# A change to a kernel

A Trainium2 kernel in raw Bass. Each change is traced through the code before it is run; then its result is given, and at the end why.

## The inputs

From the reference program:

~~~python
kernel_name = 'mk_conv_preact_d4_conv_nchw128_r2_cf0417'
~~~

The reference program's inputs, by name, type and shape:

~~~text
x: float32 [4, 64, 128, 128]
L0_conv_gn_w: float32 [64]
L0_conv_gn_b: float32 [64]
L0_conv_w1: float32 [64, 64]
L0_conv_b1: float32 [64]
L0_conv_w2: float32 [64, 64]
L0_conv_b2: float32 [64]
L1_conv_w_d: float32 [64, 64, 9]
L1_conv_b_d: float32 [64]
L1_conv_w_u: float32 [64, 64, 9]
L1_conv_b_u: float32 [64]
L1_conv_w_r: float32 [64, 64, 9]
L1_conv_b_r: float32 [64]
L1_conv_w_l: float32 [64, 64, 9]
L1_conv_b_l: float32 [64]
L2_conv_kernel_td: float32 [64, 1, 9, 64]
L2_conv_kernel_dt: float32 [64, 1, 9, 64]
L2_conv_kernel_lr: float32 [64, 1, 9, 64]
L2_conv_kernel_rl: float32 [64, 1, 9, 64]
L3_conv_qkv_w: float32 [192, 64]
L3_conv_qkv_b: float32 [192]
L3_conv_o1_w: float32 [64, 64]
L3_conv_o1_b: float32 [64]
L3_conv_o2_w: float32 [64, 64]
L3_conv_o2_b: float32 [64]
L3_conv_kln_w: float32 [8, 1, 8]
L3_conv_kln_b: float32 [8, 1, 8]
L3_conv_vln_w: float32 [8, 1, 8]
L3_conv_vln_b: float32 [8, 1, 8]
~~~

## The kernel

This version passes the check below. Parts that the changes do not touch are left out, as marked.

~~~python
import math
import numpy as np
import concourse.bass as bass
from concourse import mybir
from contextlib import ExitStack
def build_program(nc, D, out):
    F32, F32R = mybir.dt.float32, mybir.dt.float32r
    ALU, ACT, AX = mybir.AluOpType, mybir.ActivationFunctionType, mybir.AxisListType
    B, C, H, W = 4, 64, 128, 128
    P = 2 * C
    HALF = W // 2
    ROW = B * HALF
    PAIRS = H // 2
    TAPS2 = 5
    PADDED = HALF + 4
    EDGE = 2
    TAP_ORDER = (2, 1, 3, 0, 4)
    CR = 8
    CHUNKS = H // CR
    NT = CR * HALF
    WH = HALF // 2
    RING_ROWS = 64
    BIG, LOW = 32, 16
    UNITS = CHUNKS + H // LOW
    ADDS = CHUNKS + B * (H // LOW)
    SQ_PAIRS = 3
    SQS = B * (UNITS - SQ_PAIRS)
    WARM_STATS, WARM_BLOCK, WARM_SWEEP, WARM_TURN = 4, 5, 8, 16
    EPS = 1e-5
    HEADS, HD = 8, 8
    HU = HD - 1
    KVN = 2 * HEADS * HU
    PARTS = NT // P
    KV_COLS = PARTS * KVN
    GROUPS = 2 * PARTS * 2 * HEADS
    KV_TILES = B * CHUNKS
    KV_BANKS, KV_SLOTS = 3, 4
    GRAM_LAG, SCALE_LAG = 4, 2
    N_PIX = H * W
    sweeps = []
    for layer in (0, 1):
        sweeps += [(layer, "H", False), (layer, "H", True), (layer, "W", False), (layer, "W", True)]
    NS = len(sweeps)
    ctx = ExitStack()
    with ctx:
        def sb(name, shape, dt=F32):
            return ctx.enter_context(nc.sbuf_tensor(name, shape, dt))
        def sem(name):
            return ctx.enter_context(nc.semaphore(name))
        state = sb("state", [P, H, 2, B, WH])
        state_b = state[:].rearrange("p (hp s) g b w -> p hp s g b w", s=2)
        half_rows = state[:].rearrange("p h g b w -> p (h g) b w")
        res = sb("res", [P, RING_ROWS, B, WH])
        x_row = [[sb(f"x_row{c}{k}", [P, 2, PADDED]) for k in range(2)] for c in range(2)]
        biased_row = sb("biased_row", [P, 2, B, HALF])
        turn_ring = sb("turn_ring", [P, 2, 2, 2, B, WH])
        w_taps = sb("w_taps", [P, 2, TAPS2, P])
        sweep_bias = sb("sweep_bias", [P, NS])
        sweep_nbias = sb("sweep_nbias", [P, NS])
        gmats = sb("gmats", [P, 2, P])
        vecs = sb("vecs", [P, 6])
        stats = sb("stats", [P, B, CHUNKS, 6])
        sums = sb("sums", [P, 2, B, UNITS])
        minus_shift = sb("minus_shift", [P, B])
        mv = sb("mv", [P, B, 2])
        gn_mean = sb("gn_mean", [P, B])
        gn_var = sb("gn_var", [P, B])
        gn_a = sb("gn_a", [P, B])
        gn_c = sb("gn_c", [P, B])
        gn_t = sb("gn_t", [P, 4, B])
        a1 = sb("a1", [P, B])
        cb = sb("cb", [P, B])
        aff = sb("aff", [P, 2, B])
        eps_t = sb("eps_t", [P, 1])
        ffn1_w = sb("ffn1_w", [P, P])
        ffn2_w = sb("ffn2_w", [P, 2, P])
        ffn1_s = sb("ffn1_s", [P, B, P])
        ffn1_b = sb("ffn1_b", [P, B])
        ring = [0, res[:].rearrange("p r b w -> p (r b w)")]
        def in_ring(n):
            ring[0] += n
            assert ring[0] <= RING_ROWS * B * WH
            return ring[1][:, ring[0] - n:ring[0]]
        gram_kv = in_ring(KV_SLOTS * 2 * NT).rearrange("p (k u v h e) -> p k u v h e", k=KV_SLOTS, u=2 * PARTS, v=2, h=HEADS)
        hid = gram_kv.rearrange("p k u v h e -> p (k u v h e)")[:, 0:B * NT].rearrange("p (b n) -> p b n", b=B)
        sq = in_ring(2 * 2 * KV_COLS).rearrange("p (k n) -> p k n", k=2)
        ssum = in_ring(KV_SLOTS * GROUPS).rearrange("p (k n) -> p k n", k=KV_SLOTS)
        sdev = in_ring(KV_SLOTS * GROUPS).rearrange("p (k n) -> p k n", k=KV_SLOTS)
# ... lines 89 to 114 left out
        BANK = 512
        pair = [ctx.enter_context(nc.psum_tensor(f"banks{2 * i}_{2 * i + 1}", [P, 2 * BANK], F32)) for i in range(4)]
        bank = [pair[i // 2][:, (i % 2) * BANK:(i % 2 + 1) * BANK] for i in range(8)]
# ... lines 118 to 124 left out
        root_ready = sem("root_ready")
        dve_link = sem("dve_link")
        coefs_ready = sem("coefs_ready")
        ffn_up_done = sem("ffn_up_done")
        hidden_ready = sem("hidden_ready")
        x_scaled = sem("x_scaled")
        x_scaled_by_pool = sem("x_scaled_by_pool")
        ffn_down_done = sem("ffn_down_done")
        ffn_added = sem("ffn_added")
        row_ready = [sem(f"row_ready{c}") for c in range(2)]
        row_stored = [sem(f"row_stored{c}") for c in range(2)]
        conv_done = [sem(f"conv_done{c}") for c in range(2)]
        biased_row_ready = sem("biased_row_ready")
        taps_loaded = [sem(f"taps_loaded{k}") for k in range(2)]
        pair_turned = [sem(f"pair_turned{k}") for k in range(2)]
        resid_stored = sem("resid_stored")
        chunk_stored = [sem(f"chunk_stored{j}") for j in range(CHUNKS)]
        upper_loaded = [sem(f"upper_loaded{k}") for k in range(RING_ROWS // BIG)]
        lower_loaded = [sem(f"lower_loaded{k}") for k in range(RING_ROWS // LOW)]
        resid_added = sem("resid_added")
        shift_ready = sem("shift_ready")
        squares_summed = sem("squares_summed")
        halves_crossed = [sem(f"halves_crossed{j}") for j in range(CHUNKS)]
        out_stored = sem("out_stored")
        weights_folded = sem("weights_folded")
        bias_products_done = sem("bias_products_done")
        bias_rounded = sem("bias_rounded")
        bias_ready = sem("bias_ready")
        kv_done = sem("kv_done")
        kv_squared = sem("kv_squared")
        kv_copied = sem("kv_copied")
        group_sums_ready = sem("group_sums_ready")
        deviation_ready = sem("deviation_ready")
        tails_ready = sem("tails_ready")
        scale_product_ready = sem("scale_product_ready")
        inverse_ready = sem("inverse_ready")
        v_scaled = sem("v_scaled")
        gram_done = sem("gram_done")
        gram_copied = sem("gram_copied")
        pool_link = sem("pool_link")
# ... lines 165 to 167 left out
        def squares_before(u):
            return CHUNKS + ((u + 1) // 2 if u < 2 * SQ_PAIRS else u - SQ_PAIRS)
        STEPS = H - 1
        def hbase(n):
            return sum(STEPS + (0 if rev else 1) for _, _, rev in sweeps[:n])
        def row_count(n):
            return sum(STEPS + (0 if (m % 4 == 3) else 1) for m in range(n))
        def row_of(rev, i, k):
            return (H - 1 - k) - 2 * i if rev else 2 * i + k
        def tile_of(j, b):
            return half_rows[:, bass.ts(j, 2 * CR), b, :]
        def by_halves(ap):
            return ap.rearrange("p b (g w) -> p g b w", g=2)
        def cells(n, images, i, k, g):
            _, along, rev = sweeps[n]
            if along == "H":
                return state[:, row_of(rev, i, k), :, images, :]
            s = (1 - k) if rev else k
            w = (HALF - 1 - g * WH) - i if rev else i - g * WH if g else i
            return state_b[:, :, s, g, images, w].rearrange("p h b -> p b h")
        def half_of(q, b):
            at = (q + b) % 2
            return slice(at * C, (at + 1) * C)
        def halves(n, i):
            return 1 - i // WH if sweeps[n][2] else i // WH
        def as_cells(n, ap):
            return by_halves(ap) if sweeps[n][1] == "H" else ap
        def slot(n, k):
            return (k + 1) % 2 if sweeps[n][2] else k
        @block.sync
        def _(sp):
            for j in range(CHUNKS):
                sp.dma_start(state[:, j * CR:(j + 1) * CR, :, :, :].rearrange("p r g b w -> p r (g b w)"),
                             D["x"][:, j * CR:(j + 1) * CR, :]).then_inc(x_loaded[j], 16)
            def store_residual_a(j):
                for q in range(2):
                    for r in range(2):
                        src = state[q * C:(q + 1) * C, :, :, :, :].rearrange(
                            "c (j hp r) g b w -> c j hp r (g b w)", r=2, hp=CR // 2)[:, j, :, r, :]
                        dst = resid.rearrange("(j hp) (r c) s n -> j r c s hp n", hp=CR // 2, r=2)[j, r, :, q, :, :]
                        sp.dma_start(dst, src).then_inc(resid_stored, 16)
            with sp.Fori(0, CHUNKS) as j:
                sp.wait_ge(ffn_added, j * B + B)
                store_residual_a(j)
            for layer in (0, 1):
# ... lines 213 to 216 left out
                def turn(m, k):
                    hp = m * -2 + (PAIRS - 1 - k)
                    for s in range(2):
                        for q in range(2):
                            sp.dma_start(state_b[q * C:(q + 1) * C, hp, s, :, :, :],
                                         turn_ring[s * C:(s + 1) * C, k, q, :, :, :]).then_inc(pair_turned[k], 16)
# ... lines 223 to 236 left out
                def load_residual(row, rows, g, done):
                    at = row % RING_ROWS
                    for s in range(2):
                        sp.dma_start(res[:, at:at + rows, :, :].rearrange("p (hp s) b w -> p hp s (b w)", s=2)[:, :, s, :],
                                     resid.rearrange("hp p s n -> p hp s n")
                                     [:, row // 2:(row + rows) // 2, s, g * B * WH:(g + 1) * B * WH]).then_inc(done, 16)
                for u in range(H // BIG):
                    if u >= RING_ROWS // BIG:
                        sp.wait_ge(resid_added, layer * ADDS + (u - RING_ROWS // BIG + 1) * BIG // CR)
                    load_residual(u * BIG, BIG, 1, upper_loaded[u % (RING_ROWS // BIG)])
                for u in range(H // LOW):
                    if u < RING_ROWS // LOW:
                        sp.wait_ge(resid_added, layer * ADDS + (H - RING_ROWS + (u + 1) * LOW) // CR)
                    else:
                        sp.wait_ge(resid_added, layer * ADDS + CHUNKS + B * (u - RING_ROWS // LOW + 1))
                    load_residual(u * LOW, LOW, 0, lower_loaded[u % (RING_ROWS // LOW)])
                if layer == 0:
                    def cross(j):
                        sp.wait_ge(chunk_stored[j], 16)
                        sp.wait_ge(squares_summed, B * squares_before(j * CR // LOW + 1))
                        for q in range(2):
                            sp.dma_start(state_b[q * C:(q + 1) * C, j * CR // 2:(j + 1) * CR // 2, 1 - q, :, :, :]
                                         .rearrange("c hp g b w -> c hp (g b w)"),
                                         resid.rearrange("hp (r c) s n -> r c hp s n", r=2)
                                         [1 - q, :, j * CR // 2:(j + 1) * CR // 2, q, :]).then_inc(halves_crossed[j], 16)
                    for j in range(CHUNKS):
                        low = j * CR // LOW
# ... lines 264 to 272 left out
            with sp.Fori(0, CHUNKS) as j:
                sp.wait_ge(ffn_added, j * B + (B * CHUNKS + B))
                sp.dma_start(out[:, bass.ts(j, CR * ROW)], state[:].rearrange("p (j r) g b w -> p j (r g b w)", r=CR)[:, j, :]
                             ).then_inc(out_stored, 16)
            sp.wait_ge(out_stored, 16 * CHUNKS)
        @block.gpsimd
        def _(pool):
# ... lines 280 to 283 left out
            for c in range(2):
                for k in range(2):
                    nc.gpsimd.memset(x_row[c][k][:], 0.0).then_inc(memory_set, 1)
            nc.gpsimd.memset(sums[:], 0.0).then_inc(memory_set, 1)
            nc.gpsimd.memset(plain[:], 0.0).then_inc(memory_set, 1)
            nc.gpsimd.memset(picks[:].bitcast(F32), 0.0).then_inc(memory_set, 1)
# ... lines 290 to 296 left out
            pool_steps = [0]
            def pool_done(ins):
                pool_steps[0] += 1
                ins.then_inc(pool_link, 1)
                pool.wait_ge(pool_link, pool_steps[0])
            def helmert_basis():
                pool.wait_ge(block3_consts_loaded, 16 * 14)
                pool_done(nc.gpsimd.tensor_copy(prefix[:, :, :, 1], plain[:, :, :, 0]))
                for k in range(2, HD):
                    pool_done(nc.gpsimd.tensor_tensor(prefix[:, :, :, k], prefix[:, :, :, k - 1], plain[:, :, :, k - 1], ALU.add))
                for k in range(1, HD):
                    u = helmert[:, :, :, k - 1]
                    norm = 1.0 / math.sqrt(k * (k + 1))
                    pool_done(nc.gpsimd.tensor_scalar(u, plain[:, :, :, k], -k * norm, None, ALU.mult))
                    pool_done(nc.gpsimd.tensor_scalar(prefix[:, :, :, k], prefix[:, :, :, k], norm, None, ALU.mult))
                    last = nc.gpsimd.tensor_tensor(u, u, prefix[:, :, :, k], ALU.add)
                last.then_inc(basis_ready, 1)
            def tails(n):
                slot_ = n % KV_SLOTS
                pool.wait_ge(deviation_ready, n + 1)
                if n >= KV_SLOTS:
                    pool.wait_ge(gram_done, n - KV_SLOTS + 1)
                tail = gram_kv[:, slot_, :, :, :, HU]
                nc.gpsimd.tensor_scalar(tail, sdev[:, slot_, :].rearrange("p (u v h) -> p u v h", v=2, h=HEADS),
                                        EPS, None, ALU.add).then_inc(tails_ready, 1)
                pool.wait_ge(tails_ready, n + 1)
                nc.gpsimd.tensor_tensor(dprod[:, slot_, :].rearrange("p (u h) -> p u h", h=HEADS),
                                        tail[:, :, 0, :], tail[:, :, 1, :], ALU.mult).then_inc(scale_product_ready, 1)
            def scale_x(layer):
                base = B * CHUNKS * layer
                pool.wait_ge(coefs_ready, 5 if layer else 1)
                for j in range(CHUNKS):
                    for b in range(1, B):
                        pool.wait_ge(ffn_up_done, base + j * B + b + 1)
                        xs = half_rows[:, j * 2 * CR:(j + 1) * 2 * CR, b, :]
                        nc.gpsimd.tensor_scalar(xs, xs, a1[:, b:b + 1], cb[:, b:b + 1], ALU.mult,
                                                ALU.add).then_inc(x_scaled_by_pool, 1)
            scale_x(0)
            helmert_basis()
            for n in range(KV_TILES):
                tails(n)
            scale_x(1)
        @block.scalar
        def _(act):
            act.wait_ge(memory_set, 19)
            for dst, src in ((gmats[:], D["gmats"].rearrange("g p q -> p g q")), (vecs[:], D["vecs"]), (sweep_bias[:], D["sbias"])):
                act.dma_start(dst, src).then_inc(consts_loaded, 16)
            for q in range(2):
                blk = slice(q * C, (q + 1) * C)
                act.dma_start(ffn1_w[blk, blk], D["w1t"]).then_inc(consts_loaded, 16)
                act.dma_start(ffn2_w[blk, 0, blk], D["w2t"]).then_inc(consts_loaded, 16)
# ... lines 348 to 356 left out
            def load_taps(n):
                if n >= 2:
                    act.wait_ge(conv_done[1], STEPS * (n - 1))
                for q in range(2):
                    for r in range(2):
                        taps = [(s, 2 * s + q - r) for s in range(TAPS2) if 0 <= 2 * s + q - r <= 8]
                        s0, t0, cnt = taps[0][0], taps[0][1], len(taps)
                        act.dma_start(w_taps[q * C:(q + 1) * C, n % 2, s0:s0 + cnt, r * C:(r + 1) * C],
                                      D["taps"][n, :, t0:t0 + 2 * cnt - 1:2, :]).then_inc(taps_loaded[n % 2], 16)
            load_taps(0)
            def root(k):
                act.wait_ge(variance_ready, k)
                nc.scalar.activation(gn_t[:, 1, :], gn_var[:], ACT.Sqrt, bias=eps_t[:]).then_inc(root_ready, 1)
            root(1)
            root(2)
            def ffn(layer, func):
                base = B * CHUNKS * layer
                act.wait_ge(coefs_ready, 5 if layer else 1)
                def tile(j, b):
                    t = j * B + (b + base)
                    act.wait_ge(ffn_up_done, t + 1)
                    nc.scalar.activation(hid[:, b, :], bank[b], func, bias=ffn1_b[:, b:b + 1]).then_inc(hidden_ready, 1)
                with act.Fori(0, CHUNKS) as j:
                    tile(j, 0)
                    tile(j, 1)
                    xs = tile_of(j, 0)
                    nc.scalar.activation(xs, xs, ACT.Identity, scale=a1[:, 0:1], bias=cb[:, 0:1]).then_inc(x_scaled, 1)
                    tile(j, 2)
                    tile(j, 3)
            ffn(0, ACT.Relu)
            def rows(n):
                layer, along, rev = sweeps[n]
                first, start = n % 4 == 0, row_count(n)
                if n + 1 < NS and n % 4 != 2:
                    load_taps(n + 1)
                if first:
                    root(3 + layer)
                    act.wait_ge(coefs_ready, 2 + layer)
                    if layer == 0:
                        act.wait_ge(resid_stored, 16 * 4 * CHUNKS)
                    else:
                        act.wait_ge(halves_crossed[0], 32)
                if n % 4 == 2:
                    for k in range(2):
                        act.wait_ge(pair_turned[k], 64 * (PAIRS // 2) * (layer + 1))
                elif n % 4 != 0:
                    act.wait_ge(row_stored[0], STEPS * n)
                    act.wait_ge(row_stored[1], STEPS * n)
                def row(i, k, g):
                    if first:
                        for b in range(B):
                            src = state[:, row_of(rev, i, k), :, b, :]
                            last = nc.scalar.activation(biased_row[:, k, b, :].rearrange("p (g w) -> p g w", g=2), src,
                                                        ACT.Identity, scale=gn_a[:, b:b + 1], bias=aff[:, 0, b:b + 1])
                        last.then_inc(biased_row_ready, 1)
                        return
                    nc.scalar.activation(as_cells(n, biased_row[:, k, :, :]), cells(n, slice(0, B), i, k, g), ACT.Identity,
                                         bias=sweep_bias[:, n:n + 1]).then_inc(biased_row_ready, 1)
                if first:
                    for b in range(B):
# ... lines 417 to 426 left out
                def next_row(i, k, g=0):
                    for c in range(2):
                        act.wait_ge(row_ready[c], i * 2 + (hbase(n) + k - 2 + (0 if rev else 1)))
                        if not isinstance(i, int) or STEPS * n + k:
                            act.wait_ge(row_stored[c], i * 2 + (STEPS * n + k - 2))
                    row(i, k, g)
                if n == 0:
                    next_row(1, 0)
                    next_row(1, 1)
                if n == 4:
                    for j in range(CHUNKS):
                        if j:
                            act.wait_ge(halves_crossed[j], 32)
                        with act.Fori(max(j * CR // 2, 1), (j + 1) * CR // 2) as i:
                            for k in range(2):
                                next_row(i, k)
                elif n % 4 == 3:
                    first_m = PAIRS // 4 + 1
                    for start, stop in ((1, WH), (WH, 2 * first_m)):
                        with act.Fori(start, stop) as i:
                            for k in range(2):
                                next_row(i, k, halves(n, start))
                    act.wait_ge(shift_ready, layer + 1)
                    def rows_and_squares(m):
                        for t in range(B):
                            next_row(m * 2 + t // 2, t % 2, 0)
                            if t == 0:
                                act.wait_ge(resid_added, m + (layer * ADDS - first_m + 1))
                            square(layer, m - first_m, t, m * B + (layer * SQS - B * first_m))
                    rows_and_squares(first_m)
                    with act.Fori(first_m + 1, PAIRS // 2) as m:
                        rows_and_squares(m)
                else:
                    for start, stop in ((2 if n == 0 else 1, WH), (WH, PAIRS)):
                        with act.Fori(start, stop) as i:
                            for k in range(2):
                                next_row(i, k, halves(n, start))
            def square(layer, j, b, before):
                if not (isinstance(before, int) and before == 0):
                    act.wait_ge(squares_summed, before + (b - B + 1))
                nc.scalar.activation(bank[4 + b][:, 0:CR * WH].rearrange("p (r w) -> p r w", r=CR),
                                     state[:, bass.ts(j, CR), 1, b, :], ACT.Square, bias=minus_shift[:, b:b + 1],
                                     accum_out=sums[:, 1, b, bass.ds(j, 1)]).then_inc(squares_summed, 1)
            def last_squares(layer):
                j = CHUNKS - 1
                act.wait_ge(resid_added, layer * ADDS + j + 1)
                for b in range(B):
                    square(layer, j, b, layer * SQS + B * j)
                count = B * (layer * (UNITS - SQ_PAIRS) + CHUNKS)
                for u, units in [(2 * m, 2) for m in range(SQ_PAIRS)] + [(m, 1) for m in range(2 * SQ_PAIRS, H // LOW)]:
                    at, rows_, unit = u * LOW, units * LOW, CHUNKS + u
                    for b in range(B):
                        act.wait_ge(resid_added, layer * ADDS + CHUNKS + B * (u + units - 1) + b + 1)
                        act.wait_ge(squares_summed, count - 1)
                        nc.scalar.activation(pair[2 + b % 2][:, 0:rows_ * WH].rearrange("p (r w) -> p r w", r=rows_),
                                             state[:, at:at + rows_, 0, b, :], ACT.Square, bias=minus_shift[:, b:b + 1],
                                             accum_out=sums[:, 1, b, unit:unit + 1]).then_inc(squares_summed, 1)
                        count += 1
            for n in range(4):
# ... lines 486 to 493 left out
            def kv_banks(n):
                return pair[n % KV_BANKS][:].rearrange("p (q n) -> p q n", q=2)[:, :, 0:KV_COLS]
            def kv_square(n):
                act.wait_ge(kv_done, n + 1)
                if n >= 2:
                    act.wait_ge(group_sums_ready, n - 1)
                nc.scalar.activation(sq[:, n % 2, :].rearrange("p (q n) -> p q n", q=2), kv_banks(n), ACT.Square).then_inc(kv_squared, 1)
            def kv_root(n):
                act.wait_ge(group_sums_ready, n + 1)
                if n >= KV_SLOTS:
                    act.wait_ge(tails_ready, n - KV_SLOTS + 1)
                nc.scalar.activation(sdev[:, n % KV_SLOTS, :], ssum[:, n % KV_SLOTS, :], ACT.Sqrt, scale=1.0 / HU).then_inc(deviation_ready, 1)
            def kv_copy(n):
                if n >= KV_SLOTS:
                    act.wait_ge(gram_done, n - KV_SLOTS + 1)
                nc.scalar.activation(gram_kv[:, n % KV_SLOTS, :, :, :, 0:HU].rearrange("p (q t) v h e -> p q (t v h) e", q=2),
                                     kv_banks(n).rearrange("p q (g e) -> p q g e", e=HU), ACT.Copy).then_inc(kv_copied, 1)
# ... lines 511 to 520 left out
        def _(pe):
            steps = [0]
            def stat_product(g, cols):
                steps[0] += 1
                pe.wait_ge(small_operand_ready, steps[0])
                nc.tensor.matmul(bank[7][:, 0:cols.shape[-1]], gmats[:, g, :], cols, start=True, stop=True).then_inc(small_product_done, 1)
            def keep_warm(products):
                for _ in range(products):
                    nc.tensor.matmul(bank[5][:, 0:P], gmats[:, 0, :], ones[:].bitcast(F32), start=True, stop=True)
# ... lines 530 to 535 left out
            pe.wait_ge(small_operand_ready, steps[0])
            nc.tensor.matmul(bank[7][:, 0:B], ffn1_w[:], aff[:, 1, :], start=True, stop=True).then_inc(small_product_done, 1)
            keep_warm(WARM_BLOCK)
            def ffn(layer):
                base = B * CHUNKS * layer
                pe.wait_ge(coefs_ready, 5 if layer else 1)
                def up(j, b):
                    for q in range(2):
                        src, dst = slice(q * C, (q + 1) * C), half_of(q, b)
                        last = nc.tensor.matmul(bank[b][dst], ffn1_s[src, b, src],
                                                half_rows[src, j * 2 * CR:(j + 1) * 2 * CR, b, :], start=True, stop=True)
                    last.then_inc(ffn_up_done, 1)
                def down(j, b):
                    pe.wait_ge(hidden_ready, base + j * B + b + 1)
                    if j:
                        pe.wait_ge(ffn_added, base + (j - 1) * B + b + 1)
                    for q in range(2):
                        src, dst = half_of(q, b), slice(q * C, (q + 1) * C)
                        last = nc.tensor.matmul(bank[B + b][dst], ffn2_w[src, layer, src], hid[src, b, :], start=True, stop=True)
                    last.then_inc(ffn_down_done, 1)
                for j in range(CHUNKS):
                    for first in (0, 2):
                        up(j, first)
                        up(j, first + 1)
                        if first:
                            down(j, 0)
                            down(j, 1)
                        elif j:
                            down(j - 1, 2)
                            down(j - 1, 3)
                down(CHUNKS - 1, 2)
                down(CHUNKS - 1, 3)
            ffn(0)
            def conv(n, c, k, hcount):
                par, src = slot(n, k), slot(n, 1 - k)
                out_ps = bank[2 * c + par][:, 0:2 * HALF].rearrange("p (b w) -> p b w", b=2)
                pe.wait_ge(row_ready[c], hcount)
                for at, s in enumerate(TAP_ORDER):
                    lo, hi = max(0, EDGE - s), min(HALF, HALF + EDGE - s)
                    for q in range(2):
                        blk = slice(q * C, (q + 1) * C)
                        last = nc.tensor.matmul(out_ps[blk, :, lo:hi], w_taps[:, n % 2, s, blk], x_row[c][src][:, :, s + lo:s + hi],
                                                start=at == 0, stop=at == TAPS2 - 1)
                last.then_inc(conv_done[c], 1)
            def sweep(n):
                rev = sweeps[n][2]
                before = hbase(n) + (0 if rev else 1)
                pe.wait_ge(taps_loaded[n % 2], 64 * (n // 2 + 1))
                for c in range(2):
                    conv(n, c, 1, before)
                with pe.Fori(1, PAIRS) as i:
                    for k in range(2):
                        for c in range(2):
                            conv(n, c, k, i * 2 + (before + k - 1))
# ... lines 590 to 599 left out
            def operands():
                steps[0] += 1
                pe.wait_ge(small_operand_ready, steps[0])
# ... lines 603 to 608 left out
            last.then_inc(bias_products_done, 1)
            nc.tensor.matmul(bank[7][0:C, 0:B], wq_t[:], gn_c[0:C, :], start=True, stop=True).then_inc(small_product_done, 1)
            keep_warm(WARM_BLOCK)
            def kv_products(n):
# ... lines 613 to 641 left out
            for n in range(KV_TILES):
                if n == KV_BANKS - 1:
                    operands()
                    nc.tensor.matmul(bank[6][:, 0:C], uv[:, 0, :], wq[:], start=True, stop=True)
                    nc.tensor.matmul(bank[6][:, C:2 * C], uv[:, 1, :], o1_t[0:C, :], start=True, stop=True)
                    nc.tensor.matmul(bank[6][:, 2 * C:2 * C + B], uv[:, 0, :], q_col[:], start=True, stop=True).then_inc(small_product_done, 1)
                kv_products(n)
                if n >= GRAM_LAG:
# ... lines 650 to 661 left out
            nc.tensor.matmul(bank[3][:, 0:B], v_o1[:].rearrange("p r n -> p (r n)"), r_sb[:, :, P], start=False,
                             stop=True).then_inc(small_product_done, 1)
            keep_warm(WARM_BLOCK)
            ffn(1)
        @block.vector
        def _(dve):
            chain = [0]
            def link(ins):
                chain[0] += 1
                ins.then_inc(dve_link, 1)
                dve.wait_ge(dve_link, chain[0])
            gp, gq, rt = [0], [0], [0]
            def to_pe(ins):
                ins.then_inc(small_operand_ready, 1)
                gq[0] += 1
                dve.wait_ge(small_product_done, gq[0])
            def rsqrt(dst, var):
                nc.vector.tensor_copy(gn_var[:], var).then_inc(variance_ready, 1)
                rt[0] += 1
                dve.wait_ge(root_ready, rt[0])
                link(nc.vector.reciprocal(dst, gn_t[:, 1, :]))
            def from_bn_stats():
                for b in range(B):
                    ins = nc.vector.bn_aggr(mv[:, b, :], stats[:, b, :, :].rearrange("p j s -> p (j s)"))
                to_pe(ins)
            def from_sums():
                n = CR * HALF * CHUNKS
                link(nc.vector.tensor_reduce(gn_t[:, 2:4, :], sums[:], axis=AX.X, op=ALU.add))
                link(nc.vector.tensor_scalar(gn_t[:, 2:4, :], gn_t[:, 2:4, :], 1.0 / n, None, ALU.mult))
                nc.vector.tensor_copy(mv[:, :, 0], gn_t[:, 2, :])
                link(nc.vector.tensor_tensor(gn_t[:, 0, :], gn_t[:, 2, :], minus_shift[:], ALU.add))
                link(nc.vector.tensor_tensor(gn_t[:, 0, :], gn_t[:, 0, :], gn_t[:, 0, :], ALU.mult))
                to_pe(nc.vector.tensor_tensor(mv[:, :, 1], gn_t[:, 3, :], gn_t[:, 0, :], ALU.subtract))
            def group_norm():
                link(nc.vector.tensor_copy(gn_mean[:], bank[7][:, 0:B]))
                link(nc.vector.tensor_tensor(gn_t[:, 0, :], mv[:, :, 0], gn_mean[:], ALU.subtract))
                link(nc.vector.tensor_tensor(gn_t[:, 0, :], gn_t[:, 0, :], gn_t[:, 0, :], ALU.mult))
                to_pe(nc.vector.tensor_tensor(gn_t[:, 3, :], gn_t[:, 0, :], mv[:, :, 1], ALU.add))
                rsqrt(gn_a[:], bank[7][:, 0:B])
                link(nc.vector.scalar_tensor_tensor(gn_c[:], gn_mean[:], -1.0, gn_a[:], ALU.mult, ALU.mult))
            def layernorm_affines():
                dve.wait_ge(basis_ready, 1)
                for v in range(2):
                    ins = nc.vector.tensor_scalar(uv[:, v, :], helmert[0:C, 1, :, :].rearrange("p g e -> p (g e)"),
                                                  ln_cols[:, 2 * v:2 * v + 1], None, ALU.mult)
                link(ins)
                for v in range(2):
                    ins = nc.vector.scalar_tensor_tensor(uv[:, v, :], ln_tail[:], ln_cols[:, 2 * v + 1:2 * v + 2],
                                                         uv[:, v, :], ALU.mult, ALU.add)
                link(ins)
            for j in range(CHUNKS):
                dve.wait_ge(x_loaded[j], 16)
                for b in range(B):
                    ins = nc.vector.bn_stats(stats[:, b, j, :], tile_of(j, b))
            link(ins)
            dve.wait_ge(consts_loaded, 16 * 9)
            from_bn_stats()
            link(nc.vector.tensor_scalar(sweep_nbias[:], sweep_bias[:], -1.0, None, ALU.mult))
            group_norm()
            link(nc.vector.tensor_tensor(gn_t[:, 2, :], gn_var[:], gn_a[:], ALU.mult))
            to_pe(nc.vector.tensor_tensor(gn_t[:, 2, :], gn_t[:, 2, :], gn_a[:], ALU.mult))
            rsqrt(gn_t[:, 3, :], bank[7][:, 0:B])
            gw, gb, b1, b2 = (vecs[:, i:i + 1] for i in range(4))
            link(nc.vector.tensor_scalar(gn_t[:, 3, :], gn_t[:, 3, :], gw, None, ALU.mult))
            link(nc.vector.tensor_tensor(aff[:, 0, :], gn_a[:], gn_t[:, 3, :], ALU.mult))
            link(nc.vector.tensor_tensor(aff[:, 1, :], gn_c[:], gn_t[:, 3, :], ALU.mult))
            to_pe(nc.vector.tensor_scalar(aff[:, 1, :], aff[:, 1, :], gb, None, ALU.add))
            link(nc.vector.tensor_scalar(ffn1_b[:], bank[7][:, 0:B], b1, None, ALU.add))
            for b in range(B):
                nc.vector.tensor_scalar(ffn1_s[:, b, :], ffn1_w[:], aff[:, 0, b:b + 1], None, ALU.mult)
            link(nc.vector.tensor_scalar(a1[:], gn_a[:], 1.0, None, ALU.add))
            nc.vector.tensor_scalar(cb[:], gn_c[:], b2, None, ALU.add).then_inc(coefs_ready, 1)
            def ffn(layer, with_stats):
                base = B * CHUNKS * layer
                with dve.Fori(0, CHUNKS) as j:
                    for b in range(B):
                        if b == 0:
                            dve.wait_ge(x_scaled, j + (CHUNKS * layer + 1))
                        else:
                            dve.wait_ge(x_scaled_by_pool, j * (B - 1) + ((B - 1) * CHUNKS * layer + b))
                        dve.wait_ge(ffn_down_done, j * B + (base + b + 1))
                        xs = tile_of(j, b)
                        nc.vector.tensor_tensor(xs, bank[B + b].rearrange("p (r w) -> p r w", w=WH), xs,
                                                ALU.add).then_inc(ffn_added, 1)
                        if with_stats:
                            dve.wait_ge(ffn_added, j * B + (base + b + 1))
                            nc.vector.bn_stats(stats[:, b, j, :], xs).then_inc(dve_link, 1)
                if with_stats:
                    chain[0] += CHUNKS * B
                    dve.wait_ge(dve_link, chain[0])
            ffn(0, True)
            def sweep(n):
                layer, along, rev = sweeps[n]
                r0, n0 = row_count(n), STEPS * n
                turning = n % 4 == 1
                nb = sweep_nbias[:, n:n + 1]
                if not rev:
                    dve.wait_ge(biased_row_ready, r0 + 1)
                    for c in range(2):
                        new = state[:, 0, :, 2 * c:2 * c + 2, :] if along == "H" else biased_row[:, 0, 2 * c:2 * c + 2, :]
                        nc.vector.tensor_copy(as_cells(n, x_row[c][0][:, :, 2:2 + HALF]), new).then_inc(row_ready[c], 1)
                def step(i, k, c, g, ring=0):
                    par = slot(n, k)
                    dve.wait_ge(conv_done[c], i * 2 + (n0 + k))
                    if c == 0:
                        dve.wait_ge(biased_row_ready, i * 2 + (r0 + k + (0 if n % 4 == 3 else 1)))
                    ps = bank[2 * c + par][:, 0:2 * HALF].rearrange("p (b w) -> p b w", b=2)
                    br = biased_row[:, k, 2 * c:2 * c + 2, :]
                    nc.vector.scalar_tensor_tensor(x_row[c][par][:, :, 2:2 + HALF], ps, nb, br,
                                                   ALU.max, ALU.add).then_inc(row_ready[c], 1)
                    if along == "W":
                        last = nc.vector.scalar_tensor_tensor(cells(n, slice(2 * c, 2 * c + 2), i, k, g), ps, nb, br,
                                                              ALU.max, ALU.add)
                    else:
                        for b in range(2):
                            im = 2 * c + b
# ... lines 778 to 785 left out
                    def turned_pair(i, k, left):
                        if left is not None:
                            dve.wait_ge(pair_turned[k], left)
                        for r in range(2):
                            for c in range(2):
                                step(i, r, c, 0, k)
# ... lines 792 to 796 left out
                elif n % 4 == 3:
# ... lines 798 to 804 left out
                    def steps_and_chunk(m, ring_from):
                        for t in range(B):
                            for c in range(2):
                                step(m * 2 + t // 2, t % 2, c, 0)
                            j = m - mid
                            rows = state[:, bass.ts(j, CR), 1, t, :]
                            last = nc.vector.scalar_tensor_tensor(rows, rows, 1.0, res[:, bass.ts(m - ring_from, CR), t, :],
                                                                  ALU.mult, ALU.add, accum_out=sums[:, 0, t, bass.ds(j, 1)])
                        last.then_inc(resid_added, 1)
                    per, ring_slots = BIG // CR, RING_ROWS // BIG
                    for u in range(H // BIG):
                        dve.wait_ge(upper_loaded[u % ring_slots], 32 * (H // RING_ROWS * layer + u // ring_slots + 1))
                        start, ring_from = mid + u * per, mid + u // ring_slots * ring_slots * per
                        if u == 0:
                            steps_and_chunk(start, ring_from)
                            dve.wait_ge(resid_added, ADDS * layer + 1)
                            nc.vector.tensor_scalar(minus_shift[:], sums[:, 0, :, 0], -1.0 / (CR * WH), None,
                                                    ALU.mult).then_inc(shift_ready, 1)
                            start += 1
                        with dve.Fori(start, mid + (u + 1) * per) as m:
                            steps_and_chunk(m, ring_from)
                else:
                    for start, stop in ((1, WH), (WH, PAIRS)):
                        with dve.Fori(start, stop) as i:
                            for k in range(2):
                                for c in range(2):
                                    step(i, k, c, halves(n, start))
            def add_residual(layer):
                for c in range(2):
                    dve.wait_ge(row_stored[c], STEPS * 4 * (layer + 1))
                for u in range(H // LOW):
                    dve.wait_ge(lower_loaded[u % (RING_ROWS // LOW)], 32 * (H // RING_ROWS * layer + u * LOW // RING_ROWS + 1))
                    at = u * LOW
                    for b in range(B):
                        rows = state[:, at:at + LOW, 0, b, :]
                        nc.vector.scalar_tensor_tensor(rows, rows, 1.0, res[:, at % RING_ROWS:at % RING_ROWS + LOW, b, :],
                                                       ALU.mult, ALU.add,
                                                       accum_out=sums[:, 0, b, CHUNKS + u:CHUNKS + u + 1]).then_inc(resid_added, 1)
                dve.wait_ge(resid_added, ADDS * (layer + 1))
                dve.wait_ge(squares_summed, SQS * (layer + 1))
                from_sums()
            from_bn_stats()
            for layer in range(2):
                group_norm()
                nc.vector.tensor_scalar(aff[:, 0, :], gn_c[:], sweep_bias[:, 4 * layer:4 * layer + 1], None,
                                        ALU.add).then_inc(coefs_ready, 1)
                for n in range(4 * layer, 4 * layer + 4):
                    if n == 6:
                        layernorm_affines()
                    sweep(n)
                add_residual(layer)
            group_norm()
            nc.vector.tensor_copy(gnc_cols[:], gn_c[0:C, :].unsqueeze(2).to_broadcast([C, B, P])).then_inc(weights_folded, 1)
            for b in range(B):
                ins = nc.vector.tensor_scalar(kvw_s[:, b, :].rearrange("p (g e) -> p g e", e=HU), helmert[:, 0, :, 0:HU],
                                              gn_a[:, b:b + 1], None, ALU.mult)
            dve.wait_ge(bias_products_done, 1)
            dve.wait_ge(bias_rounded, 1)
            for q in range(2):
                low = slice(q * C + C // 2, (q + 1) * C)
                rows_ = bias_rows[low, :, :].rearrange("p b n -> p (b n)")
                ins = nc.vector.tensor_tensor(rows_, bank[4][low, 0:B * KVN], rows_.bitcast(F32), ALU.subtract)
            ins.then_inc(bias_ready, 1)
            gq[0] += 1
            dve.wait_ge(small_product_done, gq[0])
            nc.vector.tensor_scalar(q_col[:], bank[7][0:C, 0:B], bq[:], None, ALU.add).then_inc(small_operand_ready, 1)
            link(nc.vector.tensor_scalar(a1[:], gn_a[:], 1.0, None, ALU.add))
            nc.vector.tensor_scalar(cb[:], gn_c[:], vecs[:, 5:6], None, ALU.add).then_inc(coefs_ready, 1)
            for b in range(B):
                ins = nc.vector.tensor_scalar(o1_a[:, b, :], o1_t[:], gn_a[:, b:b + 1], None, ALU.mult)
# ... lines 875 to 880 left out
            def kv_sum(n):
                dve.wait_ge(kv_squared, n + 1)
                if n >= KV_SLOTS:
                    dve.wait_ge(deviation_ready, n - KV_SLOTS + 1)
                nc.vector.tensor_reduce(ssum[:, n % KV_SLOTS, :], sq[:, n % 2, :].rearrange("p (g e) -> p g e", e=HU),
                                        axis=AX.X, op=ALU.add).then_inc(group_sums_ready, 1)
            def kv_scale(n):
                slot_ = n % KV_SLOTS
                dve.wait_ge(scale_product_ready, n + 1)
                nc.vector.reciprocal(rkv[:, slot_, :], dprod[:, slot_, :]).then_inc(inverse_ready, 1)
                dve.wait_ge(inverse_ready, n + 1)
                dve.wait_ge(kv_copied, n + 1)
                v = gram_kv[:, slot_, :, 1, :, :]
                by = rkv[:, slot_, :].rearrange("p (u h) -> p u h", h=HEADS).unsqueeze(3).to_broadcast([P, 2 * PARTS, HEADS, HD])
                nc.vector.tensor_tensor(v, v, by, ALU.mult).then_inc(v_scaled, 1)
            for n in range(KV_TILES):
                kv_sum(n)
# ... lines 898 to 913 left out
            for b in range(B):
                for q in range(2):
                    blk = slice(q * C, (q + 1) * C)
                    ins = nc.vector.scalar_tensor_tensor(ffn1_s[blk, b, blk], bank[2][blk, b * C:(b + 1) * C], gn_a[blk, b:b + 1],
                                                         o1_a[blk, b, :], ALU.mult, ALU.add)
            ins.then_inc(coefs_ready, 1)
            ffn(1, False)
def kernel(**inputs):
# ... lines 922 to 924 left out
    B, C, H, W = f["x"].shape
# ... lines 926 to 931 left out
    arrays["sbias"] = np.stack([np.tile(f[f"L1_conv_b_{d}"], 2) for d in "durl"] + [np.tile(zero, 2)] * 4, axis=1)
# ... lines 933 to 935 left out
    arrays["vecs"] = np.stack([np.tile(f[n], 2) for n in ("L0_conv_gn_w", "L0_conv_gn_b", "L0_conv_b1", "L0_conv_b2",
# ... lines 937 to 954 left out
    D = {k[:-3]: nc.dram_tensor(k, v.shape, mybir.dt.from_np(v.dtype), kind="ExternalInput").ap() for k, v in arrays.items()}
    D["resid"] = nc.dram_tensor("resid", (H // 2, 2 * C, 2, B * W // 2), mybir.dt.float32).ap()
    out = nc.dram_tensor("out_y", (2 * C, H * B * W // 2), mybir.dt.float32, kind="ExternalOutput").ap()
# ... lines 958 to 962 left out
~~~

## The check

Each version is built for the chip and then run in the instruction-level simulator with its race detector on. The run must end, and the outputs must be finite and agree with the reference within bounds. A version can fail by a data race, a semaphore race, a deadlock, NaN or inf, wrong values, a read of memory that it has not written, or a refusal by the build. The simulator fills memory that was never written with NaN and refuses most reads of bytes that still belong to an earlier tile. The race detector takes semaphore waits and drains, with what follows from them, as order. Queue order serves between TensorE's matmuls and transposes, except in the row-tile case below; on another engine it does not order a compute instruction's write after an earlier compute instruction's read, whatever the distance. It also counts as data races, when nothing orders them, two engines on one PSUM bank and 32-partition quadrant, reads included; two matmuls from different row tiles of one tiling mode into one bank and quadrant; and two Pool instructions in which different Q7 cores both read or both write the same 16 partitions, the cores being counted from each operand's start partition. A wait on an engine's compute instruction covers its earlier compute instructions. Most reads of SBUF or PSUM bytes last written under another tensor's name are refused, padding included.

## Change 1, to the kernel above

~~~diff
--- before.py
+++ after.py
@@ -26,6 +26,7 @@
     SQ_PAIRS = 3
     SQS = B * (UNITS - SQ_PAIRS)
     WARM_STATS, WARM_BLOCK, WARM_SWEEP, WARM_TURN = 4, 5, 8, 16
+    SUMMED = (2, 3)
     EPS = 1e-5
     HEADS, HD = 8, 8
     HU = HD - 1
@@ -61,6 +62,7 @@
         vecs = sb("vecs", [P, 6])
         stats = sb("stats", [P, B, CHUNKS, 6])
         sums = sb("sums", [P, 2, B, UNITS])
+        first_tile = sb("first_tile", [P, 2, 2])
         minus_shift = sb("minus_shift", [P, B])
         mv = sb("mv", [P, B, 2])
         gn_mean = sb("gn_mean", [P, B])
@@ -143,6 +145,7 @@
         lower_loaded = [sem(f"lower_loaded{k}") for k in range(RING_ROWS // LOW)]
         resid_added = sem("resid_added")
         shift_ready = sem("shift_ready")
+        ffn_squares_summed = sem("ffn_squares_summed")
         squares_summed = sem("squares_summed")
         halves_crossed = [sem(f"halves_crossed{j}") for j in range(CHUNKS)]
         out_stored = sem("out_stored")
@@ -326,7 +329,7 @@
                 base = B * CHUNKS * layer
                 pool.wait_ge(coefs_ready, 5 if layer else 1)
                 for j in range(CHUNKS):
-                    for b in range(1, B):
+                    for b in range(layer, B):
                         pool.wait_ge(ffn_up_done, base + j * B + b + 1)
                         xs = half_rows[:, j * 2 * CR:(j + 1) * 2 * CR, b, :]
                         nc.gpsimd.tensor_scalar(xs, xs, a1[:, b:b + 1], cb[:, b:b + 1], ALU.mult,
@@ -376,13 +379,37 @@
                     t = j * B + (b + base)
                     act.wait_ge(ffn_up_done, t + 1)
                     nc.scalar.activation(hid[:, b, :], bank[b], func, bias=ffn1_b[:, b:b + 1]).then_inc(hidden_ready, 1)
-                with act.Fori(0, CHUNKS) as j:
+                def scale(j):
+                    xs = tile_of(j, 0)
+                    nc.scalar.activation(xs, xs, ACT.Identity, scale=a1[:, 0:1], bias=cb[:, 0:1]).then_inc(x_scaled, 1)
+                def square(j, b):
+                    act.wait_ge(ffn_added, j * B + b + 1)
+                    act.wait_ge(shift_ready, 1)
+                    if not isinstance(j, int) or j > 1:
+                        act.wait_ge(ffn_squares_summed, j * 2 + (b - 5))
+                    nc.scalar.activation(sq[:, b - 2, 0:NT].rearrange("p (r w) -> p r w", w=WH), tile_of(j, b), ACT.Square,
+                                         bias=minus_shift[:, b:b + 1], accum_out=sums[:, 1, b, bass.ds(j, 1)]
+                                         ).then_inc(ffn_squares_summed, 1)
+                def chunk(j, squares):
                     tile(j, 0)
                     tile(j, 1)
-                    xs = tile_of(j, 0)
-                    nc.scalar.activation(xs, xs, ACT.Identity, scale=a1[:, 0:1], bias=cb[:, 0:1]).then_inc(x_scaled, 1)
+                    if layer:
+                        scale(j)
+                    if squares:
+                        square(j + -1, 2)
                     tile(j, 2)
+                    if squares:
+                        square(j + -1, 3)
                     tile(j, 3)
+                chunk(0, False)
+                if layer == 0:
+                    chunk(1, False)
+                    chunk(2, True)
+                with act.Fori(1 if layer else 3, CHUNKS) as j:
+                    chunk(j, layer == 0)
+                if layer == 0:
+                    for b in (2, 3):
+                        square(CHUNKS - 1, b)
             ffn(0, ACT.Relu)
             def rows(n):
                 layer, along, rev = sweeps[n]
@@ -446,7 +473,7 @@
                         with act.Fori(start, stop) as i:
                             for k in range(2):
                                 next_row(i, k, halves(n, start))
-                    act.wait_ge(shift_ready, layer + 1)
+                    act.wait_ge(shift_ready, layer + 2)
                     def rows_and_squares(m):
                         for t in range(B):
                             next_row(m * 2 + t // 2, t % 2, 0)
@@ -733,22 +760,53 @@
             nc.vector.tensor_scalar(cb[:], gn_c[:], b2, None, ALU.add).then_inc(coefs_ready, 1)
             def ffn(layer, with_stats):
                 base = B * CHUNKS * layer
-                with dve.Fori(0, CHUNKS) as j:
+                def add(j, b, summed):
+                    if layer and b == 0:
+                        dve.wait_ge(x_scaled, j + 1)
+                    else:
+                        dve.wait_ge(x_scaled_by_pool, j * (B - layer) + (B * CHUNKS * layer + b + 1 - layer))
+                    dve.wait_ge(ffn_down_done, j * B + (base + b + 1))
+                    xs = tile_of(j, b)
+                    ps = bank[B + b].rearrange("p (r w) -> p r w", w=WH)
+                    if summed:
+                        nc.vector.scalar_tensor_tensor(xs, ps, 1.0, xs, ALU.mult, ALU.add,
+                                                       accum_out=sums[:, 0, b, bass.ds(j, 1)]).then_inc(ffn_added, 1)
+                        return
+                    nc.vector.tensor_tensor(xs, ps, xs, ALU.add).then_inc(ffn_added, 1)
+                    if with_stats:
+                        dve.wait_ge(ffn_added, j * B + (base + b + 1))
+                        nc.vector.bn_stats(stats[:, b, j, :], xs).then_inc(dve_link, 1)
+                if not with_stats:
+                    with dve.Fori(0, CHUNKS) as j:
+                        for b in range(B):
+                            add(j, b, False)
+                    return
+                for b in range(B):
+                    add(0, b, False)
+                chain[0] += B
+                dve.wait_ge(dve_link, chain[0])
+                for b in SUMMED:
+                    ins = nc.vector.bn_aggr(mv[:, b, :], stats[:, b, 0, :])
+                link(ins)
+                nc.vector.tensor_scalar(minus_shift[:, 2:4], mv[:, 2:4, 0], -1.0, None, ALU.mult).then_inc(shift_ready, 1)
+                link(nc.vector.tensor_scalar(first_tile[:], mv[:, 2:4, :].rearrange("p b s -> p s b"), 1.0 / CHUNKS, None, ALU.mult))
+                with dve.Fori(1, CHUNKS) as j:
                     for b in range(B):
-                        if b == 0:
-                            dve.wait_ge(x_scaled, j + (CHUNKS * layer + 1))
-                        else:
-                            dve.wait_ge(x_scaled_by_pool, j * (B - 1) + ((B - 1) * CHUNKS * layer + b))
-                        dve.wait_ge(ffn_down_done, j * B + (base + b + 1))
-                        xs = tile_of(j, b)
-                        nc.vector.tensor_tensor(xs, bank[B + b].rearrange("p (r w) -> p r w", w=WH), xs,
-                                                ALU.add).then_inc(ffn_added, 1)
-                        if with_stats:
-                            dve.wait_ge(ffn_added, j * B + (base + b + 1))
-                            nc.vector.bn_stats(stats[:, b, j, :], xs).then_inc(dve_link, 1)
-                if with_stats:
-                    chain[0] += CHUNKS * B
-                    dve.wait_ge(dve_link, chain[0])
+                        add(j, b, b in SUMMED)
+                chain[0] += (CHUNKS - 1) * (B - len(SUMMED))
+                dve.wait_ge(dve_link, chain[0])
+                for b in range(B):
+                    if b not in SUMMED:
+                        nc.vector.bn_aggr(mv[:, b, :], stats[:, b, :, :].rearrange("p j s -> p (j s)"))
+                dve.wait_ge(ffn_added, B * CHUNKS)
+                dve.wait_ge(ffn_squares_summed, len(SUMMED) * (CHUNKS - 1))
+                means = gn_t[:, 2:4, 2:4]
+                link(nc.vector.tensor_reduce(means, sums[:, :, 2:4, 1:CHUNKS], axis=AX.X, op=ALU.add))
+                link(nc.vector.scalar_tensor_tensor(means, means, 1.0 / (CR * HALF * CHUNKS), first_tile[:], ALU.mult, ALU.add))
+                nc.vector.tensor_copy(mv[:, 2:4, 0], gn_t[:, 2, 2:4])
+                link(nc.vector.tensor_tensor(gn_t[:, 0, 2:4], gn_t[:, 2, 2:4], minus_shift[:, 2:4], ALU.add))
+                link(nc.vector.tensor_tensor(gn_t[:, 0, 2:4], gn_t[:, 0, 2:4], gn_t[:, 0, 2:4], ALU.mult))
+                to_pe(nc.vector.tensor_tensor(mv[:, 2:4, 1], gn_t[:, 3, 2:4], gn_t[:, 0, 2:4], ALU.subtract))
             ffn(0, True)
             def sweep(n):
                 layer, along, rev = sweeps[n]
@@ -843,7 +901,6 @@
                 dve.wait_ge(resid_added, ADDS * (layer + 1))
                 dve.wait_ge(squares_summed, SQS * (layer + 1))
                 from_sums()
-            from_bn_stats()
             for layer in range(2):
                 group_norm()
                 nc.vector.tensor_scalar(aff[:, 0, :], gn_c[:], sweep_bias[:, 4 * layer:4 * layer + 1], None,
~~~

### Trace

1. The hunks, in order.
- `SUMMED = (2, 3)` is a new constant.
- `first_tile` [P,2,2] is a new SBUF tensor of 16 bytes per partition.
- `ffn_squares_summed` is a new semaphore.
- Pool `scale_x` now uses `range(layer, B)`: image 0 joins Pool in layer 0.
- ACT `ffn` gets `scale`, `square` and `chunk`; it writes `sq` and `sums[:, 1, 2:4, j]`, and waits on `ffn_added`, `shift_ready` and `ffn_squares_summed`.
- ACT `rows` waits for `shift_ready` at `layer + 2`.
- DVE `ffn` is rewritten: `add`, early `bn_aggr`, `minus_shift`, `first_tile`, accumulated sums and a final combine ending in `to_pe`.
- `from_bn_stats()` before the layer loop is removed.

2. Constants: CHUNKS = 16, NT = 512, UNITS = 24, PARTS = 4, KV_COLS = 448. `gram_kv` takes ring elements 0 to 4095, with `hid` in the first 2048, and `sq` takes 4096 to 5887 as [P,2,896]. `sq[:, b - 2, 0:NT]` fits and reshapes to [P,16,32], the shape of `tile_of(j, b)`. It is disjoint from `hid`, and `in_ring` only moves forward, so no other `in_ring` call takes its elements.

3. Do the Pool counts still agree with DVE? In layer 0 Pool increments 4 per chunk; `add(j, b)` waits for `j*4 + b + 1`: 1 at (0,0), 30 at (7,1), 64 at (15,3), each the exact ordinal. In layer 1 the wait is `j*3 + 64 + b`: 65 at (0,1) and 112 at (15,3), against 64 + 48 = 112. Image 0 in layer 1 waits for `x_scaled` at `j + 1`; ACT now increments that only in layer 1, from zero. The old offset `CHUNKS * layer` is gone with the increments it counted.

4. Pool's image 0 tile is scaled in place after `ffn_up_done >= base + j*B + 1`, so PE has finished reading it. `a1` and `cb` are covered by `coefs_ready`. ACT's layer 1 `scale(j)` follows `tile(j, 0)`, with its `ffn_up_done` wait, so PE's read is over there too.

5. ACT `square` counts. `chunk(2, True)` calls `square(1, 2)` and `square(1, 3)`, each the first write of its `sq` slot, so no self-wait is needed. At j = 3 in the loop the tile index is 2: image 2 waits for 4 - 3 = 1, which is (1,2), the previous writer of slot 0; image 3 waits for 2. A middle trip, tile 8: 13 and 14, where 14 squares came before. The tail, tile 15: 27 and 28, where 28 came before. Total 2 × 15 = 30, equal to `len(SUMMED) * (CHUNKS - 1)`. Each wait names an increment already issued on ACT, so ACT cannot stall on itself.

6. Is the squared tile complete? `ffn_added >= j*B + b + 1` is the ordinal of DVE's `add(j, b)`. The bias `minus_shift[:, 2:4]` carries `shift_ready` 1. Only images 2 and 3 are squared, so the unwritten columns 0 and 1 are not read here.

7. Can the new ACT waits close a cycle? `square(1, 2)` sits after `tile(2, 0)` and `tile(2, 1)`. It needs `add(1, 2)`, hence PE `down(1, 2)`. PE issues that after `up(2, 0)` and `up(2, 1)`, and it waits only for `hidden_ready` of (1,2), from ACT chunk 1, and for `ffn_added` 3. `shift_ready` needs `add(0, 3)`, whose `down(0, 3)` runs in PE's chunk 1 and needs hidden (0,3) from ACT chunk 0. `square(1, 3)` needs hidden (1,3), also earlier on ACT. The dependence always goes to the previous chunk, so it unwinds. At the end `down(15, 2)` and `down(15, 3)` need only tiles issued before the two tail squares.

8. DVE first chunk. Four `bn_stats` each increment `dve_link`; `chain[0] += B` and the wait cover them. `bn_aggr` on `stats[:, b, 0, :]` gives mean and variance for images 2 and 3, and `link` covers both. `minus_shift` and `first_tile` then read `mv`. The `link` on `first_tile` covers the `minus_shift` write too, which closes the same-engine read-after-write hazard the Trainium skill's Vector engine page warns of. `mv`'s earlier reader on PE was closed by the `small_product_done` wait.

9. The loop: images 0 and 1 give 2 × 15 = 30 `dve_link` increments, matching `(CHUNKS - 1) * (B - len(SUMMED))`. Images 2 and 3 use `scalar_tensor_tensor` with `ps` from PSUM and `xs` from SBUF, so a single PSUM input, as the PSUM page requires. `(ps*1.0) + xs` is the old result, and its sum goes to `sums[:, 0, b, j]`. The two SBUF operands start at partition 0.

10. Who wrote `sums` before? Pool's memset. Pool's later `x_scaled_by_pool` increments follow it and DVE waits on those; ACT waited for `memory_set` 19. The final reduce reads only columns 1 to 15 of images 2 and 3, under `ffn_added >= 64` and `ffn_squares_summed >= 30`. Both layers' sweeps rewrite columns 0 to 15, so `from_sums` sees no leftovers.

11. Arithmetic. Sum over 15 tiles / 8192 plus mean0 / 16 is the mean over 16 × 512 elements. The shifted squares / 8192 plus var0 / 16 give E[(x - m0)²], since tile 0's shift is its own mean. Subtracting (mean - m0)² gives the variance. `first_tile` is [s, b] through `p b s -> p s b`, matching `means` [s, b]. Shapes are [P,2,2,15] to [P,2,2].

12. The chain in the combine: each consumer follows a `link`; the unlinked `tensor_copy` into `mv[:, 2:4, 0]` and the `bn_aggr` of images 0 and 1 precede later linked instructions and the last `to_pe`. That `to_pe` replaces the removed `from_bn_stats()` one for one, so `small_operand_ready` and `gq` keep their counts.

13. `shift_ready`: ffn gives 1, sweep 3 gives 2, sweep 7 gives 3; `rows` waits for 2 and 3. DVE's later rewrite of `minus_shift` in sweep 3 comes after the 30-square wait, so no ACT read is open. The same wait precedes every sweep write to `state`.

14. Could the residual load overwrite `sq` early? `upper_loaded[1]` fills ring rows 32 to 63, which hold `sq`. SP's `ffn_added` waits do not cover ACT's last squares. SP issues the loads after the turn transfers, which move `turn_ring` data that DVE writes in sweep 1, after the wait for 30. The turn's own wait is among the lines left out (213 to 216 and 223 to 236), so its exact value is not checked. The store DMAs only read `state`, as `square` does.

15. No failure was found. The riskiest new access is ACT's `sq` and `sums` writing beside the in-place adds; `dve.wait_ge(ffn_squares_summed, len(SUMMED) * (CHUNKS - 1))` closes it towards DVE. The remaining doubt is the unseen SP wait before the residual load. The forecast is that the version passes.

Verdict before the run: it passes the check (chance of passing: 88 in 100).

### Result

The version passed the check. It also gave the right result on a Trainium2 chip.

## Why change 1 passed

A near version failed with a data race:

~~~text
RaceCondition: Single-core race (core 0)
WRITE(res) without proper synchronization with prior op WRITE(res) which is Activation instruction #40, but this WRITE is only synchronized with Activation instructions through #37.
Prior Instruction I-1229 : ACT Activation out=[dt.float32@res_set+1024:[[8192, 128], [1, 512]], dt.float32@sums_set:R[Activation_tmp_1227][[192, 128], [1, 1]]] in=[dt.float32@state_set:R[Activation_tmp_1221][[32768, 128], [128, 16], [1, 32]], dt.float32@minus_shift_set+2:[[4, 128], [1, 1]], 1, 0] func=ActivationFunctionType.Square  update:S[ffn_squares_summed]++1
[cut]
~~~

From that version to this one:

~~~diff
--- before.py
+++ after.py
@@ -386,5 +386,7 @@
                     act.wait_ge(ffn_added, j * B + b + 1)
                     act.wait_ge(shift_ready, 1)
-                    nc.scalar.activation(hid[:, b, :].rearrange("p (r w) -> p r w", w=WH), tile_of(j, b), ACT.Square,
+                    if not isinstance(j, int) or j > 1:
+                        act.wait_ge(ffn_squares_summed, j * 2 + (b - 5))
+                    nc.scalar.activation(sq[:, b - 2, 0:NT].rearrange("p (r w) -> p r w", w=WH), tile_of(j, b), ACT.Square,
                                          bias=minus_shift[:, b:b + 1], accum_out=sums[:, 1, b, bass.ds(j, 1)]
                                          ).then_inc(ffn_squares_summed, 1)
@@ -403,5 +405,6 @@
                 if layer == 0:
                     chunk(1, False)
-                with act.Fori(1 if layer else 2, CHUNKS) as j:
+                    chunk(2, True)
+                with act.Fori(1 if layer else 3, CHUNKS) as j:
                     chunk(j, layer == 0)
                 if layer == 0:
~~~

The easiest place to break was where ACT parks the unwanted squares. The near version put them in `hid[:, b, :]`, which `tile(j, b)` rewrites soon after on the same engine. The message shows a Square into `res_set+1024`, which is `hid[:, 2, :]`, as Activation #40. The later write is cut, but is likely `tile(j, 2)`, the next ACT instruction.

The counts fit. `tile(2, 2)` waits for `up(2, 2)`, which PE issues after `down(1, 3)`, and that waits for `tile(1, 3)`. Between `tile(1, 3)` and the Square stand only `tile(2, 0)` and `tile(2, 1)`, so the order reaches #37 and the Square is #40. The message, read with these counts, gives the rule: ACT queue order alone does not order two writes of the same bytes. The Trainium skill's FIFO statement on ScalarE concerns its queue, not when writes land.

The passing version writes `sq[:, b - 2, 0:NT]`, within ring elements 4096 to 5887, clear of `hid` at 0 to 2047. Each slot's reuse is ordered by `act.wait_ge(ffn_squares_summed, j * 2 + (b - 5))`: tile 2 waits for 1 and 2, tile 15 for 27 and 28. `chunk(2, True)` outside the loop gives tile 1 a Python integer, so the wait is skipped on each slot's first use, where it would be -1 and 0.

The trace in hindsight. The forecast was right. Steps 2 and 5 decided it: `sq` disjoint from `hid`, and each slot's self-wait equal to the ordinal of its previous writer. Recounted: 30 squares, 30 `dve_link` increments from `bn_stats` in the loop after the first chunk, Pool waits up to 64 and 112, and `shift_ready` at 1, 2 and 3.

Step 15 named the `sq` writes as riskiest, but quoted the DVE wait as closing them; the near failure concerned ACT against ACT, which step 5 had closed. Step 14's order of the residual load after the turn rests on left-out lines, as it says; the pass settles that no race was reported there. Step 8's earlier PE reader of `mv` also rests partly on left-out lines.

To carry over. When an added activation needs a throwaway output, check who next writes those bytes, the same engine included, and find the semaphore wait that orders the two writes. If the scratch rotates over slots, check that each wait reaches at least the ordinal of the slot's previous writer.
